# Attention phase: PSUM banks redistributed between the score tiles and the row-maximum tiles, with per-head exponentials and a single two-bank max reduction per query tile

A Trainium2 kernel in raw Bass, reviewed for correctness before it was run.

## The reference

~~~python
import numpy as np
import jax
import jax.numpy as jnp
def _softmax(x, axis=-1):
    return jax.nn.softmax(x, axis=axis)
def _gelu(x):
    return jax.nn.gelu(x, approximate=True)
def _silu(x):
    return jax.nn.silu(x)
def _sigmoid(x):
    return jax.nn.sigmoid(x)
def _layernorm(x, axis=-1, eps=1e-05):
    m = jnp.mean(x, axis=axis, keepdims=True)
    v = jnp.var(x, axis=axis, keepdims=True)
    return (x - m) / jnp.sqrt(v + eps)
def _scatter_add(tgt, idx, src, axis=0):
    return tgt.at[idx].add(src)
def _segment_sum(src, seg, n):
    return jax.ops.segment_sum(src, seg, n)
kernel_name = 'mk_prb_d1_jaxref_r8_9a3f7e'
def setup_inputs(seed: int=0):
    np.random.seed(seed)
    _w = jnp.asarray
    def _L0_attn_setup():
        import jax, jax.numpy as jnp
        import numpy as np
        B, S, E, H = (4, 256, 128, 16)
        D = E // H
        def _split_heads(x):
            b, s, _ = x.shape
            return x.reshape(b, s, H, D).transpose(0, 2, 1, 3)
        key = jax.random.key(seed)
        ks = jax.random.split(key, 6)
        scale = 1.0 / np.sqrt(E)
        return {'inputs': jax.random.normal(ks[0], (B, S, E), dtype=jnp.float32), 'Wq': jax.random.normal(ks[1], (E, E), dtype=jnp.float32) * scale, 'bq': jnp.zeros((E,), dtype=jnp.float32), 'Wk': jax.random.normal(ks[2], (E, E), dtype=jnp.float32) * scale, 'bk': jnp.zeros((E,), dtype=jnp.float32), 'Wv': jax.random.normal(ks[3], (E, E), dtype=jnp.float32) * scale, 'bv': jnp.zeros((E,), dtype=jnp.float32), 'Wo': jax.random.normal(ks[4], (E, E), dtype=jnp.float32) * scale, 'bo': jnp.zeros((E,), dtype=jnp.float32)}
    _L0_attn_in = _L0_attn_setup()
    def _L0_ffn_setup():
        import jax, jax.numpy as jnp
        import numpy as np
        TOP_K = 2
        key = jax.random.key(seed)
        k0, k1, k2, k3, k4 = jax.random.split(key, 5)
        B, S, D, H, E = (4, 256, 128, 256, 8)
        x = jax.random.normal(k0, (B, S, D), dtype=jnp.float32)
        router_w = jax.random.normal(k1, (E, D), dtype=jnp.float32) * D ** (-0.5)
        w_gate = jax.random.normal(k2, (E, D, H), dtype=jnp.float32) * D ** (-0.5)
        w_up = jax.random.normal(k3, (E, D, H), dtype=jnp.float32) * D ** (-0.5)
        w_down = jax.random.normal(k4, (E, H, D), dtype=jnp.float32) * H ** (-0.5)
        return {'x': x, 'router_w': router_w, 'w_gate': w_gate, 'w_up': w_up, 'w_down': w_down}
    _L0_ffn_in = _L0_ffn_setup()
    _d = {'L0_attn_inputs': _L0_attn_in['inputs'], 'L0_attn_Wq': _L0_attn_in['Wq'], 'L0_attn_bq': _L0_attn_in['bq'], 'L0_attn_Wk': _L0_attn_in['Wk'], 'L0_attn_bk': _L0_attn_in['bk'], 'L0_attn_Wv': _L0_attn_in['Wv'], 'L0_attn_bv': _L0_attn_in['bv'], 'L0_attn_Wo': _L0_attn_in['Wo'], 'L0_attn_bo': _L0_attn_in['bo'], 'L0_ffn_router_w': _L0_ffn_in['router_w'], 'L0_ffn_w_gate': _L0_ffn_in['w_gate'], 'L0_ffn_w_up': _L0_ffn_in['w_up'], 'L0_ffn_w_down': _L0_ffn_in['w_down']}
    _x0 = _d['L0_attn_inputs']
    _d['L0_attn_inputs'] = jax.random.normal(jax.random.fold_in(jax.random.key(seed), 1), (4, 1024, 128), dtype=_x0.dtype)
    del _x0
    return _d
def reference(L0_attn_inputs, L0_attn_Wq, L0_attn_bq, L0_attn_Wk, L0_attn_bk, L0_attn_Wv, L0_attn_bv, L0_attn_Wo, L0_attn_bo, L0_ffn_router_w, L0_ffn_w_gate, L0_ffn_w_up, L0_ffn_w_down):
    def _L0_attn_ref(inputs, Wq, bq, Wk, bk, Wv, bv, Wo, bo):
        import jax, jax.numpy as jnp
        import numpy as np
        B, S, E, H = (4, 256, 128, 16)
        D = E // H
        def _split_heads(x):
            b, s, _ = x.shape
            return x.reshape(b, s, H, D).transpose(0, 2, 1, 3)
        q = _split_heads(inputs @ Wq + bq)
        k = _split_heads(inputs @ Wk + bk)
        v = _split_heads(inputs @ Wv + bv)
        inv_sqrt_d = jnp.float32(1.0) / jnp.sqrt(jnp.float32(D))
        scores = jnp.einsum('bhqd,bhkd->bhqk', q, k) * inv_sqrt_d
        weights = jax.nn.softmax(scores, axis=-1)
        attn = jnp.einsum('bhqk,bhkd->bhqd', weights, v)
        attn = attn.transpose(0, 2, 1, 3).reshape(inputs.shape[0], -1, E)
        return attn @ Wo + bo
    def _L0_ffn_ref(x, router_w, w_gate, w_up, w_down):
        import jax, jax.numpy as jnp
        import numpy as np
        TOP_K = 2
        B, S, D = x.shape
        E = router_w.shape[0]
        xt = x.reshape(-1, D)
        logits = xt @ router_w.T
        topk_vals, topk_idx = jax.lax.top_k(logits, TOP_K)
        g = jax.nn.sigmoid(topk_vals)
        g = g / (g.sum(axis=-1, keepdims=True) + 1e-10)
        out = jnp.zeros_like(xt)
        for e in range(E):
            ge = jnp.sum(jnp.where(topk_idx == e, g, jnp.zeros_like(g)), axis=-1)
            h = jax.nn.silu(xt @ w_gate[e]) * (xt @ w_up[e])
            out = out + ge[:, None] * (h @ w_down[e])
        return out.reshape(B, S, D)
    x = L0_attn_inputs
    xn = _layernorm(x, axis=-1)
    x = x + _L0_attn_ref(xn, L0_attn_Wq, L0_attn_bq, L0_attn_Wk, L0_attn_bk, L0_attn_Wv, L0_attn_bv, L0_attn_Wo, L0_attn_bo) + _L0_ffn_ref(xn, L0_ffn_router_w, L0_ffn_w_gate, L0_ffn_w_up, L0_ffn_w_down)
    return x
_drawn_inputs = setup_inputs
def setup_inputs(seed=0):
    import zlib
    import numpy as np
    out = dict(_drawn_inputs(seed))
    spreads = {'L0_attn_bq': (0.0, 0.8),
     'L0_attn_bk': (0.0, 0.8),
     'L0_attn_bv': (0.0, 0.1),
     'L0_attn_bo': (0.0, 0.1)}
    factors = {}
    for name, (base, spread) in spreads.items():
        noise = np.random.default_rng([zlib.crc32(name.encode()), seed]).standard_normal(out[name].shape)
        drawn = base * np.exp(spread * noise) if base else spread * noise
        out[name] = jnp.asarray(drawn.astype(out[name].dtype))
    for name, factor in factors.items():
        out[name] = (out[name] * factor).astype(out[name].dtype)
    return out
~~~

## The kernel before

This version passed the check below.

~~~python
from contextlib import ExitStack
import numpy as np
import concourse.bass as bass
from concourse import mybir
F32 = mybir.dt.float32
BF16 = mybir.dt.bfloat16
ALU = mybir.AluOpType
ACT = mybir.ActivationFunctionType
AX = mybir.AxisListType
P = 128
B, S, E = 4, 1024, 128
H = 16
D = E // H
NE = 8
F = 256
T = B * S
NT = T // P
CH = 512
NC = T // CH
TPC = CH // P
HG = 4
NG = B * H // HG
NH = 2 * NG
KT = S // P
PARTS = 3
ROWS = PARTS * PARTS * D
SHIFT = 96
KX = SHIFT
KS = SHIFT + PARTS
NBUF = 3
SCALE = float(np.float32(1.0) / np.sqrt(np.float32(D)))
EPS = 1e-5
BIG = 1.7e38
LOADS = 16 * (PARTS + PARTS * PARTS)
def build(nc, x, Wq, bq, Wk, bk, Wv, bv, Wo, bo, router_w, w_gate, w_up, w_down, out):
    ctx = ExitStack()
    with ctx:
        ctx.enter_context(nc.allow_non_contiguous_dma(reason="bias columns"))
        def sb(name, shape, dt=F32):
            return ctx.enter_context(nc.sbuf_tensor(name, shape, dt))
        def sem(name):
            return ctx.enter_context(nc.semaphore(name))
        def dram(name, shape, dt):
            return nc.dram_tensor(name, shape, dt).ap()
        parts_dram = [dram(f"{z}_parts", [B, HG, 2, PARTS, D * HG, CH], BF16) for z in "qk"]
        gates_dram = dram("gates", [NE, T], F32)
        shift_dram = dram("shift", [2, PARTS, HG * TPC, P], BF16)
        x_ffn = sb("x_ffn", [P, T])
        x_all = x_ffn[:, :].rearrange("p (n e) -> p n e", e=E)
        xnT_attn = sb("xnT_attn", [P, T])
        attn_all = xnT_attn[:, :].rearrange("p (n q c) -> p n q c", n=NH, q=TPC)
        v_all = sb("v_all", [P, B, HG, KT, HG * D])
        w_gu = sb("w_gu", [P, 2, NE, F])
        probs = w_gu[:, :, :, :].rearrange("p a b c -> p (a b c)").rearrange(
            "p (u a h q) -> p u a h q", u=2, a=2, h=2)
        w_dn = sb("w_dn", [P, NE, F // P, E])
        wq_in, wk_in, wv, wo = (sb(n, [P, E]) for n in ("wq_in", "wk_in", "wv", "wo"))
        wqk = sb("wqk", [P, 2, E])
        bqk = sb("bqk", [P, 2])
        bq_in = sb("bq_in", [P, 1])
        bo_col = sb("bo_col", [P, 1])
        bv_row = sb("bv_row", [P, E])
        rw_in = sb("rw_in", [NE, E])
        rwT = sb("rwT", [P, NE])
        ident = sb("ident", [P, P])
        rank = sb("rank", [P, NE])
        zero = sb("zero", [P, 1])
        stats = sb("stats", [P, NT, 6])
        mom = sb("mom", [P, 5, NT])
        xn = sb("xn", [P, 2, TPC, E])
        xnT_st = sb("xnT_st", [P, 2, CH])
        lg = sb("lg", [P, NT, NE])
        gm = sb("gm", [P, 8, 2, NT])
        gate_en = sb("gate_en", [P, NE, NT])
        gate_T = sb("gate_T", [P, 2, P])
        gate_bc = sb("gate_bc", [P, 4, 2, CH])
        silu = sb("silu", [P, 2, CH])
        hu = sb("hu", [P, 2, CH])
        hid = sb("hid", [P, 4, CH])
        gt = hid[:, :, :].rearrange("p a t -> p (a t)")[:, 0:6 * NT * NE].rearrange("p (k n e) -> p k n e", k=6, e=NE)
        qk_f = sb("qk_f", [P, 2, CH])
        qk_r = sb("qk_r", [P, 2, CH])
        qk_p = sb("qk_p", [P, 2, 2, PARTS, CH], BF16)
        qk_buf = sb("qk_buf", [P, NBUF, 2, 2, HG, CH], BF16)
        q_sb = [qk_buf[:, s, 0] for s in range(NBUF)]
        k_sb = [qk_buf[:, s, 1] for s in range(NBUF)]
        vx = [sb(f"vx{s}", [P, KT, HG, 32]) for s in range(NBUF)]
        mx = sb("mx", [P, 2, HG * TPC, 2])
        mneg = sb("mneg", [P, 2, HG * TPC])
        m_parts = sb("m_parts", [HG * TPC, 2, PARTS, P], BF16)
        m_rest = sb("m_rest", [HG * TPC, 2, P])
        oT = xn[:, :, :, :].rearrange("p s j e -> p s (j e)")
        recip = sb("recip", [P, 2, HG * TPC])
        late = [qk_buf[:, s].rearrange("p z a h q -> p (z a h q)").bitcast(F32) for s in range(NBUF)]
        def late_tile(s, k):
            return late[s][:, k * CH:(k + 1) * CH]
        ps = ctx.enter_context(nc.psum_tensor("ps", [P, 8, CH], F32))
        x_t = x.rearrange("b (m p) e -> p (b m) e", p=P)
        out_c = out.rearrange("b (a q p) e -> (b a) p q e", a=2, q=TPC)
        x_c = x.rearrange("b (a q p) e -> (b a) p q e", a=2, q=TPC)
        def sems(name, n=2):
            return [sem(f"{name}{k}") for k in range(n)]
        x_in, proj_in, small_in, ffn_in = sems("x_in", 4), sem("proj_in"), sem("small_in"), sem("ffn_in")
        ident_step, const_step, stat_done, mom_step = (sem(n) for n in ("ident_step", "const_step", "stat_done", "mom_step"))
        var_ready, std_ready, rw_T, rw_ready = (sem(n) for n in ("var_ready", "std_ready", "rw_T", "rw_ready"))
        xn_ready, xn_T, xnT_st_ready, xnT_ready = (sems(n) for n in ("xn_ready", "xn_T", "xnT_st_ready", "xnT_ready"))
        v_ps, v_ready = sems("v_ps"), sems("v_ready")
        gexp_in, gexp_out, gate_ready, gate_Tps = (sem(n) for n in ("gexp_in", "gexp_out", "gate_ready", "gate_Tps"))
        gate_Tsb, gate_stored, gate_in = sem("gate_Tsb"), sem("gate_stored"), sems("gate_in", 4)
        gu_ready, silu_ready, hu_ready = (sems(n) for n in ("gu_ready", "silu_ready", "hu_ready"))
        hid_ready, down_done, ffn_ready = sems("hid_ready", 4), sems("down_done", 4), sems("ffn_ready")
        qk_ps, qk_f_ready, parts_ready, split_step = sems("qk_ps"), sems("qk_f_ready"), sems("parts_ready"), sem("split_step")
        parts_stored, qk_in = sems("parts_stored"), sems("qk_in", NBUF)
        rows_const, vx_const, vx_ready = sem("rows_const"), sem("vx_const"), sem("vx_ready")
        scores_ready, exp_done, pv_done = sem("scores_ready"), sem("exp_done"), sem("pv_done")
        x_ready, max_done, mneg_ready, m_T = (sem(n) for n in ("x_ready", "max_done", "mneg_ready", "m_T"))
        m_hi, m_read, m_mid, m_rest2, m_split = (sem(n) for n in ("m_hi", "m_read", "m_mid", "m_rest2", "m_split"))
        m_stored, m_in = sem("m_stored"), sem("m_in")
        o_out, o_T, recip_ready, attn_ready = (sem(n) for n in ("o_out", "o_T", "recip_ready", "attn_ready"))
        a_staged, a_T, a_sb, a_proj, y_T_in, y_T, y_ready = (sems(n) for n in (
            "a_staged", "a_T", "a_sb", "a_proj", "y_T_in", "y_T", "y_ready"))
        x2_in, y_out = sems("x2_in"), sems("y_out")
        def group(i, c):
            return 3 * i + c // 2
        def buf(c):
            return (c // 2) % NBUF
        def turn(i, c):
            return i + c // 2 // NBUF
        def over_halves(eng, step):
            for c in range(2):
                step(0, c, c)
            with eng.Fori(0, (NH - 8) // 6) as i:
                for c in range(2, 8):
                    step(i, c, None)
            for c in range(NH - 6, NH):
                step(0, c, c)
        block = ctx.enter_context(nc.Block())
        @block.sync
        def _(sp):
            for k in range(4):
                n = NT // 4
                sp.dma_start(x_all[:, k * n:(k + 1) * n, :], x_t[:, k * n:(k + 1) * n, :]).then_inc(x_in[k], 16)
            sp.dma_start(wv[:, :], Wv).then_inc(proj_in, 16)
            sp.dma_start(wq_in[:, :], Wq).then_inc(proj_in, 16)
            sp.dma_start(wk_in[:, :], Wk).then_inc(proj_in, 16)
            sp.dma_start(wo[:, :], Wo).then_inc(proj_in, 16)
            sp.dma_start(rw_in[:, :], router_w).then_inc(small_in, 16)
            sp.dma_start(bv_row[:, :], bv.rearrange("(a e) -> a e", a=1).broadcast_to([P, E])).then_inc(small_in, 16)
            sp.dma_start(bo_col[:, :], bo.rearrange("(e a) -> e a", a=1)).then_inc(small_in, 16)
            for g in range(HG):
                for col, b_dram in ((bq_in[:, 0:1], bq), (bqk[:, 1:2], bk)):
                    for d in range(D):
                        r = g * 32 + d * HG
                        src = b_dram.rearrange("(g h d a) -> g d h a", g=HG, h=HG, a=1)[g, d]
                        sp.dma_start(col[r:r + HG, :], src).then_inc(small_in, 16)
            sp.dma_start(w_gu[:, 0, :, :], w_gate.rearrange("e d f -> d e f")).then_inc(ffn_in, 16)
            sp.dma_start(w_gu[:, 1, :, :], w_up.rearrange("e d f -> d e f")).then_inc(ffn_in, 16)
            sp.dma_start(w_dn[:, :, :, :].rearrange("p e k d -> p (e k) d"),
                         w_down.rearrange("e (k p) d -> p (e k) d", p=P)).then_inc(ffn_in, 16)
            sp.wait_ge(gate_Tsb, 1)
            sp.dma_start(gates_dram.rearrange("(k e) (n t) -> (e n) k t", k=2, t=P), gate_T[:, :, :]).then_inc(gate_stored, 16)
            sp.wait_ge(gate_stored, 16)
            def load_gates(c, r):
                sp.dma_start(gate_bc[:, r, :, :],
                             gates_dram[2 * r:2 * r + 2, bass.ds(c * CH, CH)].rearrange("(a e) t -> a e t", a=1)
                             .broadcast_to([P, 2, CH])).then_inc(gate_in[r], 16)
            def serve_chunk(i, s, more):
                c = 2 * i + s
                if more:
                    for r in range(4):
                        sp.wait_ge(hid_ready[3], 4 * c + r + 1)
                        load_gates(c + 1, r)
                for z in range(2):
                    sp.wait_ge(parts_ready[z], c + 1)
                    for k in range(PARTS):
                        sp.dma_start(parts_dram[z][bass.ds(i, 1), :, s, k].rearrange("b g r t -> (b g) r t"),
                                     qk_p[:, s, z, k, :]).then_inc(parts_stored[s], 16)
            for r in range(4):
                load_gates(0, r)
            with sp.Fori(0, NC // 2 - 1) as i:
                for s in range(2):
                    serve_chunk(i, s, True)
            serve_chunk(NC // 2 - 1, 0, True)
            serve_chunk(NC // 2 - 1, 1, False)
            for s in range(2):
                sp.wait_ge(parts_stored[s], 16 * 2 * PARTS * (NC // 2))
            def load_group(g, s):
                k_src = parts_dram[1].rearrange("b g a k (d h) t -> (b g) (k d) a (h t)", h=HG)[bass.ds(g, 1)] \
                    .rearrange("g r a t -> (g r) a t")
                for copy in range(PARTS):
                    r = copy * PARTS * D
                    sp.dma_start(k_sb[s][r:r + PARTS * D].rearrange("r a h t -> r a (h t)"), k_src).then_inc(qk_in[s], 16)
                for part in range(PARTS):
                    q_src = parts_dram[0].rearrange("b g a k (d h) t -> (b g) k d a (h t)", h=HG)[bass.ds(g, 1), part] \
                        .rearrange("g r a t -> (g r) a t")
                    for copy in range(PARTS):
                        r = (part * PARTS + copy) * D
                        sp.dma_start(q_sb[s][r:r + D].rearrange("r a h t -> r a (h t)"), q_src).then_inc(qk_in[s], 16)
            sp.wait_ge(rows_const, 4 * NBUF)
            for g in range(NBUF):
                load_group(g, g)
            def shift_rows(i, c):
                n = 6 * i + c
                sp.wait_ge(m_split, n + 1)
                sp.dma_start(shift_dram[c % 2].rearrange("k a t -> a k t"), m_parts[:, c % 2]).then_inc(m_stored, 16)
                sp.wait_ge(m_stored, 16 * n + 16)
                sp.dma_start(q_sb[buf(c)][SHIFT:SHIFT + PARTS, c % 2].rearrange("r h q -> r (h q)"),
                               shift_dram[c % 2].rearrange("k a t -> k (a t)")).then_inc(m_in, 16)
            sp.wait_ge(qk_in[0], LOADS)
            shift_rows(0, 0)
            def step(i, c, n):
                if c % 2 == 0 and c >= 2 and (n is None or n + 4 < NH):
                    sp.wait_ge(scores_ready, 32 * group(i, c))
                    load_group(group(i, c + 4), buf(c + 4))
                if n is None or n + 1 < NH:
                    shift_rows(i, c + 1)
            over_halves(sp, step)
            sp.wait_ge(attn_ready, NH)
            for s in range(2):
                sp.dma_start(late_tile(s, 3).rearrange("p (q e) -> p q e", e=E), x_c[s]).then_inc(x2_in[s], 16)
            with sp.Fori(0, NC // 2 - 1) as i:
                for s in range(2):
                    sp.wait_ge(y_ready[s], i + 1)
                    sp.dma_start(out_c[bass.ds(2 * i + s, 1)].rearrange("c p q e -> (c p) q e"),
                                 late_tile(2, s).rearrange("p (q e) -> p q e", e=E)).then_inc(y_out[s], 16)
                    sp.dma_start(late_tile(s, 3).rearrange("p (q e) -> p q e", e=E),
                                 x_c[bass.ds(2 * i + s + 2, 1)].rearrange("c p q e -> (c p) q e")).then_inc(x2_in[s], 16)
            for s in range(2):
                sp.wait_ge(y_ready[s], NC // 2)
                sp.dma_start(out_c[NC - 2 + s], late_tile(2, s).rearrange("p (q e) -> p q e", e=E)).then_inc(y_out[s], 16)
            for s in range(2):
                sp.wait_ge(y_out[s], 16 * (NC // 2))
        @block.gpsimd
        def _(pool):
            pool.memset(ident[:, :], 0.0).then_inc(ident_step, 1)
            pool.memset(zero[:, :], 0.0).then_inc(ident_step, 1)
            pool.wait_ge(ident_step, 2)
            pool.affine_select(out=ident[:, :], in_=ident[:, :], compare_op=ALU.not_equal, fill=1.0, base=0,
                               pattern=[[-1, P]], channel_multiplier=1).then_inc(ident_step, 1)
            pool.wait_ge(ident_step, 3)
            def copy(to, of, shape):
                zero_bc = zero[:, :] if len(shape) == 1 else zero[:, :].rearrange("p (a b) -> p a b", a=1) \
                    if len(shape) == 2 else zero[:, :].rearrange("p (a b c) -> p a b c", a=1, b=1)
                return pool.tensor_tensor(to, of, zero_bc.broadcast_to([P, *shape]), ALU.add)
            with pool.Fori(0, NC // 2) as i:
                for s in range(2):
                    pool.wait_ge(xnT_st_ready[s], i + 1)
                    copy(xnT_attn[:, bass.ds((2 * i + s) * CH, CH)], xnT_st[:, s, :], [CH]).then_inc(xnT_ready[s], 1)
            def fill_v(g, s):
                copy(vx[s][:, :, :, 0:D],
                                 v_all[:, :, :, :, :].rearrange("p b g k (h d) -> p (b g) k h d", d=D)[:, bass.ds(g, 1)]
                     .rearrange("p a k h d -> p (a k) h d"), [KT, HG, D]).then_inc(vx_ready, 1)
            for s in range(2):
                pool.wait_ge(xnT_ready[s], NC // 2)
            steps = 0
            for s in range(NBUF):
                for rows, z, value in ((slice(64, 96), 0, 0.0), (slice(64, 96), 1, 0.0),
                                       (slice(96, 128), 0, 0.0), (slice(96, 128), 1, 1.0)):
                    if steps:
                        pool.wait_ge(rows_const, steps)
                    pool.memset(qk_buf[rows, s, z], value).then_inc(rows_const, 1)
                    steps += 1
            pool.wait_ge(rows_const, steps)
            for s in range(NBUF):
                pool.memset(vx[s][:, :, :, D + 1:32], 0.0)
                pool.memset(vx[s][:, :, :, D:D + 1], 1.0).then_inc(vx_const, 1)
            for s in range(2):
                pool.wait_ge(v_ready[s], NC // 2)
            pool.wait_ge(vx_const, NBUF)
            for g in range(NBUF):
                fill_v(g, g)
            with pool.Fori(0, NC // 2) as i:
                for s in range(2):
                    for z in range(2):
                        m = 4 * (4 * i + 2 * s + z)
                        part = qk_p[:, s, z]
                        pool.wait_ge(qk_f_ready[z], 2 * i + s + 1)
                        pool.wait_ge(parts_stored[s], 16 * 2 * PARTS * i)
                        copy(part[:, 0], qk_f[:, z], [CH]).then_inc(split_step, 1)
                        pool.wait_ge(split_step, m + 1)
                        pool.tensor_tensor(qk_r[:, 0], qk_f[:, z], part[:, 0], ALU.subtract).then_inc(split_step, 1)
                        pool.wait_ge(split_step, m + 2)
                        copy(part[:, 1], qk_r[:, 0], [CH]).then_inc(split_step, 1)
                        pool.wait_ge(split_step, m + 3)
                        pool.tensor_tensor(qk_r[:, 1], qk_r[:, 0], part[:, 1], ALU.subtract).then_inc(split_step, 1)
                        pool.wait_ge(split_step, m + 4)
                        copy(part[:, 2], qk_r[:, 1], [CH]).then_inc(parts_ready[z], 1)
            def step(i, c, n):
                if c % 2 == 0 and c >= 2 and (n is None or n + 4 < NH):
                    pool.wait_ge(pv_done, 16 * group(i, c))
                    fill_v(group(i, c + 4), buf(c + 4))
            over_halves(pool, step)
        @block.scalar
        def _(act):
            act.wait_ge(var_ready, 1)
            act.activation(mom[:, 4, :], mom[:, 3, :], ACT.Sqrt).then_inc(std_ready, 1)
            act.wait_ge(rw_T, 1)
            act.activation(rwT[:, :], ps[:, 6, 0:NE], ACT.Copy).then_inc(rw_ready, 1)
            with act.Fori(0, NC // 2) as i:
                for s in range(2):
                    act.wait_ge(xn_T[s], i + 1)
                    act.wait_ge(v_ps[s], i)
                    act.wait_ge(xnT_ready[s], i)
                    act.activation(xnT_st[:, s, :], ps[:, s, :], ACT.Copy).then_inc(xnT_st_ready[s], 1)
            act.wait_ge(gexp_in, 1)
            act.activation(gm[:, 2], gm[:, 1], ACT.Exp).then_inc(gexp_out, 1)
            act.wait_ge(gate_Tps, 1)
            act.activation(gate_T[:, :, :], ps[:, 6, 0:2 * P].rearrange("p (k t) -> p k t", k=2), ACT.Copy).then_inc(gate_Tsb, 1)
            with act.Fori(0, NC // 2) as i:
                for s in range(2):
                    c = 2 * i + s
                    for j in range(16):
                        k = j % 2
                        act.wait_ge(gu_ready[k], 8 * c + j // 2 + 1)
                        act.wait_ge(hu_ready[k], 8 * c + j // 2)
                        act.activation(silu[:, k, :], ps[:, k, :], ACT.Silu).then_inc(silu_ready[k], 1)
                    for z in range(2):
                        act.wait_ge(qk_ps[z], c + 1)
                        act.wait_ge(parts_ready[z], c)
                        act.activation(qk_f[:, z, :], ps[:, 6 + z, :], ACT.Identity, bias=bqk[:, z:z + 1],
                                       scale=SCALE if z == 0 else 1.0).then_inc(qk_f_ready[z], 1)
                    act.wait_ge(down_done[3], 4 * c + 4)
                    act.activation(x_ffn[:, bass.ds(c * CH, CH)], ps[:, 4 + s, :], ACT.Copy).then_inc(ffn_ready[s], 1)
            def step(i, c, n):
                for kt in range(KT):
                    u = 8 * (6 * i + c) + kt
                    for pair in range(2):
                        act.wait_ge(scores_ready, 2 * u + pair + 1)
                        if pair == 0 and (n is None or u >= 2):
                            act.wait_ge(pv_done, u - 1)
                        act.activation(probs[:, kt % 2, pair], ps[:, 2 * pair:2 * pair + 2, :], ACT.Exp).then_inc(exp_done, 1)
                    if kt == 0 and (n is None or n >= 1):
                        evacuate(i, c - 1, n is None or n >= 3)
            def evacuate(i, c, reused):
                n = 6 * i + c
                act.wait_ge(pv_done, 8 * n + 8)
                if reused:
                    act.wait_ge(o_T, n - 1)
                act.activation(oT[:, c % 2, :], ps[:, 6, :], ACT.Copy).then_inc(o_out, 1)
            over_halves(act, step)
            evacuate(0, NH - 1, True)
            with act.Fori(0, NC // 2) as i:
                for s in range(2):
                    act.wait_ge(a_T[s], i + 1)
                    act.wait_ge(a_proj[s], i)
                    act.activation(late_tile(s, 1), ps[:, s, :], ACT.Copy).then_inc(a_sb[s], 1)
        @block.vector
        def _(dve):
            step_no = [0]
            def then(ins):
                step_no[0] += 1
                ins.then_inc(mom_step, 1)
                dve.wait_ge(mom_step, step_no[0])
            dve.memset(rank[:, :], 0.0).then_inc(const_step, 1)
            dve.wait_ge(const_step, 1)
            for e in range(NE):
                dve.memset(rank[:, e:e + 1], float(NE - e)).then_inc(const_step, 1)
            for k in range(4):
                dve.wait_ge(x_in[k], 16)
                with dve.Fori(k * NT // 4, (k + 1) * NT // 4) as n:
                    dve.bn_stats(stats[:, bass.ds(n, 1), :].rearrange("p a s -> p (a s)"),
                                 x_all[:, bass.ds(n, 1), :].rearrange("p a e -> p (a e)")).then_inc(stat_done, 1)
            dve.wait_ge(stat_done, NT)
            mean_e, m2_e, mean_o, m2_o = (stats[:, :, k] for k in (1, 2, 4, 5))
            then(dve.tensor_tensor(mom[:, 0, :], mean_e, mean_o, ALU.add))
            then(dve.tensor_scalar(mom[:, 0, :], mom[:, 0, :], 0.5, None, ALU.mult))
            then(dve.tensor_tensor(mom[:, 1, :], mean_e, mean_o, ALU.subtract))
            then(dve.scalar_tensor_tensor(mom[:, 1, :], mom[:, 1, :], 0.25, mom[:, 1, :], ALU.mult, ALU.mult))
            then(dve.tensor_tensor(mom[:, 2, :], m2_e, m2_o, ALU.add))
            then(dve.scalar_tensor_tensor(mom[:, 2, :], mom[:, 2, :], 1.0 / E, mom[:, 1, :], ALU.mult, ALU.add))
            dve.tensor_scalar(mom[:, 3, :], mom[:, 2, :], EPS, None, ALU.add).then_inc(var_ready, 1)
            dve.wait_ge(std_ready, 1)
            then(dve.reciprocal(mom[:, 1, :], mom[:, 4, :]))
            dve.wait_ge(proj_in, 64)
            for z, w in enumerate((wq_in, wk_in)):
                dve.tensor_copy(wqk[:, z, :].rearrange("p (g d h) -> p g d h", g=HG, d=D),
                                w[:, :].rearrange("p (g h d) -> p g d h", g=HG, h=HG)).then_inc(const_step, 1)
            dve.wait_ge(small_in, 16 * (3 + 2 * HG * D))
            dve.tensor_scalar(bqk[:, 0:1], bq_in[:, :], SCALE, None, ALU.mult).then_inc(const_step, 1)
            with dve.Fori(0, NC // 2) as i:
                for s in range(2):
                    dve.wait_ge(xn_T[s], i)
                    for j in range(TPC):
                        n = (2 * i + s) * TPC + j
                        ins = dve.tensor_scalar(xn[:, s, j, :], x_all[:, bass.ds(n, 1), :].rearrange("p a e -> p (a e)"),
                                                mom[:, 0, bass.ds(n, 1)], mom[:, 1, bass.ds(n, 1)],
                                                ALU.subtract, ALU.mult)
                    ins.then_inc(xn_ready[s], 1)
                for s in range(2):
                    c = 2 * i + s
                    dve.wait_ge(v_ps[s], i + 1)
                    dve.tensor_copy(lg[:, bass.ds(c * TPC, TPC), :],
                                    ps[:, 4 + s, 0:TPC * NE].rearrange("p (j e) -> p j e", e=NE))
                    dve.tensor_tensor(v_all[:, bass.ds(i, 1), :, s * TPC:(s + 1) * TPC, :]
                                      .rearrange("p b g k c -> p (b k) g c"),
                                      ps[:, 2 + s, :].rearrange("p (k g c) -> p k g c", k=TPC, g=HG),
                                      bv_row[:, :].rearrange("p (a g c) -> p a g c", a=1, g=HG)
                                      .broadcast_to([P, TPC, HG, HG * D]), ALU.add).then_inc(v_ready[s], 1)
            for s in range(2):
                dve.wait_ge(v_ready[s], NC // 2)
            dve.wait_ge(const_step, NE + 1)
            rank_bc = rank[:, :].rearrange("p (a e) -> p a e", a=1).broadcast_to([P, NT, NE])
            def bc(v):
                return v.rearrange("p (n a) -> p n a", a=1).broadcast_to([P, NT, NE])
            def largest(logits, k):
                then(dve.tensor_reduce(gm[:, 0, k, :], logits, AX.X, ALU.max))
                then(dve.tensor_tensor(gt[:, 0], logits, bc(gm[:, 0, k, :]), ALU.is_equal))
                then(dve.tensor_tensor(gt[:, 0], gt[:, 0], rank_bc, ALU.mult))
                then(dve.tensor_reduce(gm[:, 7, k, :], gt[:, 0], AX.X, ALU.max))
                then(dve.tensor_tensor(gt[:, 1 + k], rank_bc, bc(gm[:, 7, k, :]), ALU.is_equal))
            largest(lg[:, :, :], 0)
            then(dve.tensor_scalar(gt[:, 3], gt[:, 1], -2.0 * BIG, BIG, ALU.mult, ALU.add))
            then(dve.tensor_tensor(gt[:, 3], gt[:, 3], lg[:, :, :], ALU.min))
            largest(gt[:, 3], 1)
            dve.tensor_scalar(gm[:, 1], gm[:, 0], -1.0, 80.0, ALU.mult, ALU.min).then_inc(gexp_in, 1)
            dve.wait_ge(gexp_out, 1)
            then(dve.tensor_scalar(gm[:, 3], gm[:, 2], 1.0, None, ALU.add))
            then(dve.reciprocal(gm[:, 4], gm[:, 3]))
            then(dve.tensor_tensor(gm[:, 5, 0, :], gm[:, 4, 0, :], gm[:, 4, 1, :], ALU.add))
            then(dve.tensor_scalar(gm[:, 5, 0, :], gm[:, 5, 0, :], 1e-10, None, ALU.add))
            then(dve.reciprocal(gm[:, 5, 1, :], gm[:, 5, 0, :]))
            for k in range(2):
                then(dve.tensor_tensor(gm[:, 6, k, :], gm[:, 4, k, :], gm[:, 5, 1, :], ALU.mult))
            for k in range(2):
                then(dve.tensor_tensor(gt[:, 4 + k], gt[:, 1 + k], bc(gm[:, 6, k, :]), ALU.mult))
            dve.tensor_tensor(gate_en[:, :, :].rearrange("p e n -> p n e"), gt[:, 4], gt[:, 5], ALU.add).then_inc(gate_ready, 1)
            with dve.Fori(0, NC // 2) as i:
                for s in range(2):
                    c = 2 * i + s
                    for j in range(16):
                        k, r, e = j % 2, j // 4, (j // 2) % 2
                        dve.wait_ge(silu_ready[k], 8 * c + j // 2 + 1)
                        dve.tensor_tensor(hu[:, k, :], silu[:, k, :], ps[:, 2 + k, :], ALU.mult).then_inc(hu_ready[k], 1)
                        if j % 4 == 0:
                            dve.wait_ge(gate_in[r], 16 * c + 16)
                        dve.wait_ge(hu_ready[k], 8 * c + j // 2 + 1)
                        dve.wait_ge(down_done[j % 4], 4 * c + j // 4)
                        dve.tensor_tensor(hid[:, j % 4, :], hu[:, k, :], gate_bc[:, r, e, :], ALU.mult).then_inc(hid_ready[j % 4], 1)
            def maxima(i, c, kt):
                n = 6 * i + c
                for j in range(4 * kt, 4 * kt + 4):
                    dve.wait_ge(x_ready, 32 * n + j + 1)
                    dve.tensor_reduce(mx[:, c % 2, j // 2, j % 2:j % 2 + 1], ps[:, 4 + j % 2, :], AX.X, ALU.max).then_inc(max_done, 1)
            def negate(i, c, reused):
                n = 6 * i + c
                dve.wait_ge(max_done, 32 * n + 32)
                if reused:
                    dve.wait_ge(m_T, n - 1)
                dve.tensor_reduce(mneg[:, c % 2, :], mx[:, c % 2, :, :], AX.X, ALU.max, negate=True).then_inc(mneg_ready, 1)
            def split_max(i, c, reused):
                n, k = 6 * i + c, c % 2
                src = ps[0:HG * TPC, 7, 0:P]
                dve.wait_ge(m_T, n + 1)
                if reused:
                    dve.wait_ge(m_stored, 16 * n - 16)
                dve.tensor_copy(m_parts[:, k, 0], src).then_inc(m_hi, 1)
                dve.wait_ge(m_hi, n + 1)
                dve.tensor_tensor(m_rest[:, 0], src, m_parts[:, k, 0], ALU.subtract).then_inc(m_read, 1)
                dve.wait_ge(m_read, n + 1)
                dve.tensor_copy(m_parts[:, k, 1], m_rest[:, 0]).then_inc(m_mid, 1)
                dve.wait_ge(m_mid, n + 1)
                dve.tensor_tensor(m_rest[:, 1], m_rest[:, 0], m_parts[:, k, 1], ALU.subtract).then_inc(m_rest2, 1)
                dve.wait_ge(m_rest2, n + 1)
                dve.tensor_copy(m_parts[:, k, 2], m_rest[:, 1]).then_inc(m_split, 1)
            def divide(i, c):
                n = 6 * i + c
                o = ps[:, 7, :].rearrange("p (a c) -> p a c", c=32)
                dve.wait_ge(o_T, n + 1)
                dve.reciprocal(recip[:, c % 2, :], o[:, :, D:D + 1].rearrange("p a c -> p (a c)")).then_inc(recip_ready, 1)
                dve.wait_ge(recip_ready, n + 1)
                dve.tensor_tensor(attn_all[:, bass.ds(n, 1), :, :].rearrange("p n q (h d) -> p (n q h) d", d=D),
                                  o[:, :, 0:D],
                                  recip[:, c % 2, :].rearrange("p (a c) -> p a c", c=1).broadcast_to([P, HG * TPC, D]),
                                  ALU.mult).then_inc(attn_ready, 1)
            for c in range(2):
                for kt in range(KT):
                    maxima(0, c, kt)
                negate(0, c, False)
            split_max(0, 0, False)
            def step(i, c, n):
                for kt in range(KT):
                    if n is None or n + 2 < NH:
                        maxima(i, c + 2, kt)
                    if kt == 3 and (n is None or n + 1 < NH):
                        split_max(i, c + 1, n is None or n >= 1)
                    if kt == 6 and (n is None or n >= 1):
                        divide(i, c - 1)
                if n is None or n + 2 < NH:
                    negate(i, c + 2, True)
            over_halves(dve, step)
            divide(0, NH - 1)
            dve.wait_ge(attn_ready, NH)
            with dve.Fori(0, NC // 2) as i:
                for s in range(2):
                    dve.wait_ge(a_T[s], i)
                    for q in range(TPC):
                        ins = dve.tensor_copy(late_tile(s, 0)[:, q * E:(q + 1) * E].rearrange("p (g c) -> p g c", g=HG),
                                              xnT_attn[:, :].rearrange("p (b g a q c) -> p b a q g c", b=B, g=HG, a=2, q=TPC)
                                              [:, bass.ds(i, 1), s, q].rearrange("p b g c -> p (b g) c"))
                    ins.then_inc(a_staged[s], 1)
                for s in range(2):
                    dve.wait_ge(a_proj[s], i + 1)
                    dve.wait_ge(y_T[s], i)
                    dve.scalar_tensor_tensor(late_tile(s, 2), ps[:, 2 + s, :], bo_col[:, 0:1],
                                             x_ffn[:, bass.ds((2 * i + s) * CH, CH)], ALU.add, ALU.add).then_inc(y_T_in[s], 1)
                for s in range(2):
                    dve.wait_ge(y_T[s], i + 1)
                    dve.wait_ge(x2_in[s], 16 * i + 16)
                    dve.wait_ge(y_out[s], 16 * i)
                    dve.tensor_tensor(late_tile(2, s), ps[:, 4 + s, :], late_tile(s, 3), ALU.add).then_inc(y_ready[s], 1)
        @block.tensor
        def _(pe):
            pe.wait_ge(ident_step, 3)
            pe.wait_ge(small_in, 16 * (3 + 2 * HG * D))
            pe.transpose(ps[:, 6, 0:NE], rw_in[:, :], ident[0:NE, 0:NE]).then_inc(rw_T, 1)
            pe.wait_ge(rw_ready, 1)
            pe.wait_ge(proj_in, 64)
            with pe.Fori(0, NC // 2) as i:
                for s in range(2):
                    pe.wait_ge(xn_ready[s], i + 1)
                    pe.wait_ge(xnT_st_ready[s], i)
                    for j in range(TPC):
                        mm = pe.transpose(ps[:, s, j * P:(j + 1) * P], xn[:, s, j, :], ident[:, :])
                    mm.then_inc(xn_T[s], 1)
                for s in range(2):
                    pe.wait_ge(xnT_st_ready[s], i + 1)
                    pe.wait_ge(v_ready[s], i)
                    for j in range(TPC):
                        tok = xnT_st[:, s, j * P:(j + 1) * P]
                        pe.matmul(ps[:, 4 + s, j * NE:(j + 1) * NE], tok, rwT[:, :], start=True, stop=True)
                        mm = pe.matmul(ps[:, 2 + s, j * E:(j + 1) * E], tok, wv[:, :], start=True, stop=True)
                    mm.then_inc(v_ps[s], 1)
            pe.wait_ge(gate_ready, 1)
            for k in range(2):
                mm = pe.transpose(ps[:, 6, k * P:(k + 1) * P],
                                  gate_en[:, 4 * k:4 * k + 4, :].rearrange("p e n -> p (e n)"), ident[:, :])
            mm.then_inc(gate_Tps, 1)
            pe.wait_ge(gate_Tsb, 1)
            pe.wait_ge(ffn_in, 48)
            pe.wait_ge(const_step, NE + 4)
            for s in range(2):
                pe.wait_ge(xnT_ready[s], NC // 2)
            with pe.Fori(0, NC // 2) as i:
                for s in range(2):
                    c = 2 * i + s
                    tokens = xnT_attn[:, bass.ds(c * CH, CH)]
                    def down(j):
                        pe.wait_ge(hid_ready[j % 4], 4 * c + j // 4 + 1)
                        if j == 0:
                            pe.wait_ge(ffn_ready[s], i)
                        pe.matmul(ps[:, 4 + s, :], w_dn[:, j // 2, j % 2, :], hid[:, j % 4, :],
                                  start=(j == 0), stop=(j == 15)).then_inc(down_done[j % 4], 1)
                    def project(z):
                        pe.wait_ge(qk_f_ready[z], c)
                        pe.matmul(ps[:, 6 + z, :], wqk[:, z, :], tokens, start=True, stop=True).then_inc(qk_ps[z], 1)
                    for j in range(16):
                        k, e, f = j % 2, j // 2, (j % 2) * P
                        pe.wait_ge(hu_ready[k], 8 * c + j // 2)
                        pe.matmul(ps[:, k, :], w_gu[:, 0, e, f:f + P], tokens, start=True, stop=True)
                        pe.matmul(ps[:, 2 + k, :], w_gu[:, 1, e, f:f + P], tokens, start=True, stop=True).then_inc(gu_ready[k], 1)
                        if j >= 2:
                            down(j - 2)
                    project(0)
                    down(14)
                    project(1)
                    down(15)
            for s in range(2):
                pe.wait_ge(ffn_ready[s], NC // 2)
                pe.wait_ge(qk_f_ready[s], NC)
            pe.wait_ge(rows_const, 4 * NBUF)
            def maxima(i, c, kt):
                n, s = 6 * i + c, buf(c)
                if kt == 0 and c % 2 == 0:
                    pe.wait_ge(qk_in[s], LOADS * (turn(i, c) + 1))
                for j in range(4 * kt, 4 * kt + 4):
                    h, q, half = j // 8, j // 2 % TPC, j % 2
                    if c >= 1 or j >= 2:
                        pe.wait_ge(max_done, 32 * n + j - 1)
                    pe.matmul(ps[:, 4 + half, :], q_sb[s][0:KX, c % 2, h, q * P:(q + 1) * P], k_sb[s][0:KX, half, h, :],
                              start=True, stop=True).then_inc(x_ready, 1)
            def turn_max(i, c, first):
                n = 6 * i + c
                pe.wait_ge(mneg_ready, n + 1)
                if not first:
                    pe.wait_ge(attn_ready, n - 2)
                pe.transpose(ps[0:HG * TPC, 7, 0:P], mneg[:, c % 2, :], ident[:, :]).then_inc(m_T, 1)
            def turn_output(i, c):
                n = 6 * i + c
                pe.wait_ge(o_out, n + 1)
                if type(n) is int and n >= NH - 2:
                    pe.wait_ge(attn_ready, n)
                else:
                    pe.wait_ge(m_read, n + 3)
                for q in range(TPC):
                    mm = pe.transpose(ps[:, 7, q * P:(q + 1) * P], oT[:, c % 2, q * P:(q + 1) * P], ident[:, :])
                mm.then_inc(o_T, 1)
            def scores(i, c, kt, first):
                n, s = 6 * i + c, buf(c)
                u = 8 * n + kt
                if kt == 0:
                    pe.wait_ge(m_in, 16 * n + 16)
                for pair in range(2):
                    if not first:
                        pe.wait_ge(exp_done, 2 * u + pair - 1)
                    for h in (2 * pair, 2 * pair + 1):
                        mm = pe.matmul(ps[:, h, :], k_sb[s][0:KS, kt // 4, h, kt % 4 * P:(kt % 4 + 1) * P],
                                       q_sb[s][0:KS, c % 2, h, :], start=True, stop=True)
                    mm.then_inc(scores_ready, 1)
            def weigh(i, c, kt):
                n, s = 6 * i + c, buf(c)
                pe.wait_ge(exp_done, 2 * (8 * n + kt) + 2)
                if kt == 0:
                    if c >= 1:
                        pe.wait_ge(o_out, n)
                    if c % 2 == 0:
                        pe.wait_ge(vx_ready, group(i, c) + 1)
                for h in range(HG):
                    mm = pe.matmul(ps[32 * h:32 * h + 32, 6, :], vx[s][:, kt, h, :], probs[:, kt % 2, h // 2, h % 2, :],
                                   start=(kt == 0), stop=(kt == KT - 1))
                mm.then_inc(pv_done, 1)
            for c in range(2):
                for kt in range(KT):
                    maxima(0, c, kt)
            turn_max(0, 0, True)
            def step(i, c, n):
                for kt in range(KT):
                    scores(i, c, kt, n == 0 and kt == 0)
                    if kt >= 1:
                        weigh(i, c, kt - 1)
                    elif n is None or n >= 1:
                        weigh(i, c - 1, KT - 1)
                    if n is None or n + 2 < NH:
                        maxima(i, c + 2, kt)
                    if kt == 2 and (n is None or n + 1 < NH):
                        turn_max(i, c + 1, n is not None and n < 2)
                    if kt == 5 and (n is None or n >= 1):
                        turn_output(i, c - 1)
            over_halves(pe, step)
            weigh(0, NH - 1, KT - 1)
            turn_output(0, NH - 1)
            with pe.Fori(0, NC // 2) as i:
                for s in range(2):
                    pe.wait_ge(a_staged[s], i + 1)
                    pe.wait_ge(a_sb[s], i)
                    for q in range(TPC):
                        mm = pe.transpose(ps[:, s, q * P:(q + 1) * P], late_tile(s, 0)[:, q * P:(q + 1) * P], ident[:, :])
                    mm.then_inc(a_T[s], 1)
                for s in range(2):
                    pe.wait_ge(a_sb[s], i + 1)
                    pe.wait_ge(y_T_in[s], i)
                    pe.matmul(ps[:, 2 + s, :], wo[:, :], late_tile(s, 1), start=True, stop=True).then_inc(a_proj[s], 1)
                for s in range(2):
                    pe.wait_ge(y_T_in[s], i + 1)
                    pe.wait_ge(y_ready[s], i)
                    for q in range(TPC):
                        mm = pe.transpose(ps[:, 4 + s, q * P:(q + 1) * P], late_tile(s, 2)[:, q * P:(q + 1) * P], ident[:, :])
                    mm.then_inc(y_T[s], 1)
_INS = ["L0_attn_inputs", "L0_attn_Wq", "L0_attn_bq", "L0_attn_Wk", "L0_attn_bk", "L0_attn_Wv", "L0_attn_bv",
        "L0_attn_Wo", "L0_attn_bo", "L0_ffn_router_w", "L0_ffn_w_gate", "L0_ffn_w_up", "L0_ffn_w_down"]
def kernel(**inputs):
    import concourse.bacc as bacc
    from concourse.bass_utils import run_bass_kernel_spmd
    nc = bacc.Bacc("TRN2", target_bir_lowering=False, num_devices=1)
    arrays, args = {}, []
    for name in _INS:
        a = np.ascontiguousarray(inputs[name])
        arrays[name] = a
        args.append(nc.dram_tensor(name, a.shape, mybir.dt.from_np(a.dtype), kind="ExternalInput").ap())
    y = nc.dram_tensor("y", (B, S, E), F32, kind="ExternalOutput").ap()
    build(nc, *args, y)
    return run_bass_kernel_spmd(nc, [arrays], core_ids=[0]).results[0]["y"]
~~~

## The change

The change gives the row-maximum pass four PSUM banks (2 to 5) in two alternating pairs. Vector can then reduce a whole 1024-key row in one negated `AX.XY` reduction straight into `mneg`, and the `mx` buffer and the separate `negate` step go away. The scores shrink to two alternating banks (0 and 1), with one exponential and one semaphore increment per head. TensorE interleaves the two halves of each score step with the two maximum tiles and the weighting matmuls, so no engine waits long on another.

~~~diff
--- before.py
+++ after.py
@@ -50,10 +50,9 @@
         xnT_attn = sb("xnT_attn", [P, T])
         attn_all = xnT_attn[:, :].rearrange("p (n q c) -> p n q c", n=NH, q=TPC)
         v_all = sb("v_all", [P, B, HG, KT, HG * D])
         w_gu = sb("w_gu", [P, 2, NE, F])
-        probs = w_gu[:, :, :, :].rearrange("p a b c -> p (a b c)").rearrange(
-            "p (u a h q) -> p u a h q", u=2, a=2, h=2)
+        probs = w_gu[:, :, :, :].rearrange("p a b c -> p (a b c)").rearrange("p (u h q) -> p u h q", u=2, h=HG)
         w_dn = sb("w_dn", [P, NE, F // P, E])
         wq_in, wk_in, wv, wo = (sb(n, [P, E]) for n in ("wq_in", "wk_in", "wv", "wo"))
         wqk = sb("wqk", [P, 2, E])
         bqk = sb("bqk", [P, 2])
@@ -84,9 +83,8 @@
         qk_buf = sb("qk_buf", [P, NBUF, 2, 2, HG, CH], BF16)
         q_sb = [qk_buf[:, s, 0] for s in range(NBUF)]
         k_sb = [qk_buf[:, s, 1] for s in range(NBUF)]
         vx = [sb(f"vx{s}", [P, KT, HG, 32]) for s in range(NBUF)]
-        mx = sb("mx", [P, 2, HG * TPC, 2])
         mneg = sb("mneg", [P, 2, HG * TPC])
         m_parts = sb("m_parts", [HG * TPC, 2, PARTS, P], BF16)
         m_rest = sb("m_rest", [HG * TPC, 2, P])
         oT = xn[:, :, :, :].rearrange("p s j e -> p s (j e)")
@@ -112,9 +110,9 @@
         qk_ps, qk_f_ready, parts_ready, split_step = sems("qk_ps"), sems("qk_f_ready"), sems("parts_ready"), sem("split_step")
         parts_stored, qk_in = sems("parts_stored"), sems("qk_in", NBUF)
         rows_const, vx_const, vx_ready = sem("rows_const"), sem("vx_const"), sem("vx_ready")
         scores_ready, exp_done, pv_done = sem("scores_ready"), sem("exp_done"), sem("pv_done")
-        x_ready, max_done, mneg_ready, m_T = (sem(n) for n in ("x_ready", "max_done", "mneg_ready", "m_T"))
+        x_ready, max_done, m_T = (sem(n) for n in ("x_ready", "max_done", "m_T"))
         m_hi, m_read, m_mid, m_rest2, m_split = (sem(n) for n in ("m_hi", "m_read", "m_mid", "m_rest2", "m_split"))
         m_stored, m_in = sem("m_stored"), sem("m_in")
         o_out, o_T, recip_ready, attn_ready = (sem(n) for n in ("o_out", "o_T", "recip_ready", "attn_ready"))
         a_staged, a_T, a_sb, a_proj, y_T_in, y_T, y_ready = (sems(n) for n in (
@@ -209,9 +207,9 @@
             sp.wait_ge(qk_in[0], LOADS)
             shift_rows(0, 0)
             def step(i, c, n):
                 if c % 2 == 0 and c >= 2 and (n is None or n + 4 < NH):
-                    sp.wait_ge(scores_ready, 32 * group(i, c))
+                    sp.wait_ge(scores_ready, 8 * KT * group(i, c))
                     load_group(group(i, c + 4), buf(c + 4))
                 if n is None or n + 1 < NH:
                     shift_rows(i, c + 1)
             over_halves(sp, step)
@@ -322,14 +320,14 @@
                     act.wait_ge(down_done[3], 4 * c + 4)
                     act.activation(x_ffn[:, bass.ds(c * CH, CH)], ps[:, 4 + s, :], ACT.Copy).then_inc(ffn_ready[s], 1)
             def step(i, c, n):
                 for kt in range(KT):
-                    u = 8 * (6 * i + c) + kt
-                    for pair in range(2):
-                        act.wait_ge(scores_ready, 2 * u + pair + 1)
-                        if pair == 0 and (n is None or u >= 2):
+                    u = KT * (6 * i + c) + kt
+                    for h in range(HG):
+                        act.wait_ge(scores_ready, 4 * u + h + 1)
+                        if h == 0 and (n is None or u >= 2):
                             act.wait_ge(pv_done, u - 1)
-                        act.activation(probs[:, kt % 2, pair], ps[:, 2 * pair:2 * pair + 2, :], ACT.Exp).then_inc(exp_done, 1)
+                        act.activation(probs[:, kt % 2, h], ps[:, h % 2, :], ACT.Exp).then_inc(exp_done, 1)
                     if kt == 0 and (n is None or n >= 1):
                         evacuate(i, c - 1, n is None or n >= 3)
             def evacuate(i, c, reused):
                 n = 6 * i + c
@@ -435,19 +433,16 @@
                             dve.wait_ge(gate_in[r], 16 * c + 16)
                         dve.wait_ge(hu_ready[k], 8 * c + j // 2 + 1)
                         dve.wait_ge(down_done[j % 4], 4 * c + j // 4)
                         dve.tensor_tensor(hid[:, j % 4, :], hu[:, k, :], gate_bc[:, r, e, :], ALU.mult).then_inc(hid_ready[j % 4], 1)
-            def maxima(i, c, kt):
+            def maxima(i, c, kt, reused=True):
                 n = 6 * i + c
-                for j in range(4 * kt, 4 * kt + 4):
-                    dve.wait_ge(x_ready, 32 * n + j + 1)
-                    dve.tensor_reduce(mx[:, c % 2, j // 2, j % 2:j % 2 + 1], ps[:, 4 + j % 2, :], AX.X, ALU.max).then_inc(max_done, 1)
-            def negate(i, c, reused):
-                n = 6 * i + c
-                dve.wait_ge(max_done, 32 * n + 32)
-                if reused:
+                if kt == 0 and reused:
                     dve.wait_ge(m_T, n - 1)
-                dve.tensor_reduce(mneg[:, c % 2, :], mx[:, c % 2, :, :], AX.X, ALU.max, negate=True).then_inc(mneg_ready, 1)
+                for r in (2 * kt, 2 * kt + 1):
+                    dve.wait_ge(x_ready, 16 * n + r + 1)
+                    dve.tensor_reduce(mneg[:, c % 2, r:r + 1], ps[:, 2 + 2 * (r % 2):4 + 2 * (r % 2), :], AX.XY, ALU.max,
+                                      negate=True).then_inc(max_done, 1)
             def split_max(i, c, reused):
                 n, k = 6 * i + c, c % 2
                 src = ps[0:HG * TPC, 7, 0:P]
                 dve.wait_ge(m_T, n + 1)
@@ -473,10 +468,9 @@
                                   recip[:, c % 2, :].rearrange("p (a c) -> p a c", c=1).broadcast_to([P, HG * TPC, D]),
                                   ALU.mult).then_inc(attn_ready, 1)
             for c in range(2):
                 for kt in range(KT):
-                    maxima(0, c, kt)
-                negate(0, c, False)
+                    maxima(0, c, kt, False)
             split_max(0, 0, False)
             def step(i, c, n):
                 for kt in range(KT):
                     if n is None or n + 2 < NH:
@@ -484,10 +478,8 @@
                     if kt == 3 and (n is None or n + 1 < NH):
                         split_max(i, c + 1, n is None or n >= 1)
                     if kt == 6 and (n is None or n >= 1):
                         divide(i, c - 1)
-                if n is None or n + 2 < NH:
-                    negate(i, c + 2, True)
             over_halves(dve, step)
             divide(0, NH - 1)
             dve.wait_ge(attn_ready, NH)
             with dve.Fori(0, NC // 2) as i:
@@ -567,21 +559,22 @@
             for s in range(2):
                 pe.wait_ge(ffn_ready[s], NC // 2)
                 pe.wait_ge(qk_f_ready[s], NC)
             pe.wait_ge(rows_const, 4 * NBUF)
-            def maxima(i, c, kt):
+            def maxima(i, c, r):
                 n, s = 6 * i + c, buf(c)
-                if kt == 0 and c % 2 == 0:
+                if r == 0 and c % 2 == 0:
                     pe.wait_ge(qk_in[s], LOADS * (turn(i, c) + 1))
-                for j in range(4 * kt, 4 * kt + 4):
-                    h, q, half = j // 8, j // 2 % TPC, j % 2
-                    if c >= 1 or j >= 2:
-                        pe.wait_ge(max_done, 32 * n + j - 1)
-                    pe.matmul(ps[:, 4 + half, :], q_sb[s][0:KX, c % 2, h, q * P:(q + 1) * P], k_sb[s][0:KX, half, h, :],
-                              start=True, stop=True).then_inc(x_ready, 1)
+                h, q = r // TPC, r % TPC
+                if c >= 1 or r >= 2:
+                    pe.wait_ge(max_done, 16 * n + r - 1)
+                for half in range(2):
+                    mm = pe.matmul(ps[:, 2 + 2 * (r % 2) + half, :], q_sb[s][0:KX, c % 2, h, q * P:(q + 1) * P],
+                                   k_sb[s][0:KX, half, h, :], start=True, stop=True)
+                mm.then_inc(x_ready, 1)
             def turn_max(i, c, first):
                 n = 6 * i + c
-                pe.wait_ge(mneg_ready, n + 1)
+                pe.wait_ge(max_done, 16 * n + 16)
                 if not first:
                     pe.wait_ge(attn_ready, n - 2)
                 pe.transpose(ps[0:HG * TPC, 7, 0:P], mneg[:, c % 2, :], ident[:, :]).then_inc(m_T, 1)
             def turn_output(i, c):
@@ -593,45 +586,47 @@
                     pe.wait_ge(m_read, n + 3)
                 for q in range(TPC):
                     mm = pe.transpose(ps[:, 7, q * P:(q + 1) * P], oT[:, c % 2, q * P:(q + 1) * P], ident[:, :])
                 mm.then_inc(o_T, 1)
-            def scores(i, c, kt, first):
+            def scores(i, c, kt, h, first):
                 n, s = 6 * i + c, buf(c)
-                u = 8 * n + kt
-                if kt == 0:
+                if kt == 0 and h == 0:
                     pe.wait_ge(m_in, 16 * n + 16)
-                for pair in range(2):
-                    if not first:
-                        pe.wait_ge(exp_done, 2 * u + pair - 1)
-                    for h in (2 * pair, 2 * pair + 1):
-                        mm = pe.matmul(ps[:, h, :], k_sb[s][0:KS, kt // 4, h, kt % 4 * P:(kt % 4 + 1) * P],
-                                       q_sb[s][0:KS, c % 2, h, :], start=True, stop=True)
-                    mm.then_inc(scores_ready, 1)
+                if not first:
+                    pe.wait_ge(exp_done, 4 * (KT * n + kt) + h - 1)
+                pe.matmul(ps[:, h % 2, :], k_sb[s][0:KS, kt // 4, h, kt % 4 * P:(kt % 4 + 1) * P],
+                          q_sb[s][0:KS, c % 2, h, :], start=True, stop=True).then_inc(scores_ready, 1)
             def weigh(i, c, kt):
                 n, s = 6 * i + c, buf(c)
-                pe.wait_ge(exp_done, 2 * (8 * n + kt) + 2)
+                pe.wait_ge(exp_done, 4 * (KT * n + kt) + 4)
                 if kt == 0:
                     if c >= 1:
                         pe.wait_ge(o_out, n)
                     if c % 2 == 0:
                         pe.wait_ge(vx_ready, group(i, c) + 1)
                 for h in range(HG):
-                    mm = pe.matmul(ps[32 * h:32 * h + 32, 6, :], vx[s][:, kt, h, :], probs[:, kt % 2, h // 2, h % 2, :],
+                    mm = pe.matmul(ps[32 * h:32 * h + 32, 6, :], vx[s][:, kt, h, :], probs[:, kt % 2, h, :],
                                    start=(kt == 0), stop=(kt == KT - 1))
                 mm.then_inc(pv_done, 1)
             for c in range(2):
                 for kt in range(KT):
-                    maxima(0, c, kt)
+                    for r in (2 * kt, 2 * kt + 1):
+                        maxima(0, c, r)
             turn_max(0, 0, True)
             def step(i, c, n):
                 for kt in range(KT):
-                    scores(i, c, kt, n == 0 and kt == 0)
+                    for h in range(2):
+                        scores(i, c, kt, h, n == 0 and kt == 0)
+                    if n is None or n + 2 < NH:
+                        maxima(i, c + 2, 2 * kt)
                     if kt >= 1:
                         weigh(i, c, kt - 1)
                     elif n is None or n >= 1:
                         weigh(i, c - 1, KT - 1)
+                    for h in range(2, HG):
+                        scores(i, c, kt, h, False)
                     if n is None or n + 2 < NH:
-                        maxima(i, c + 2, kt)
+                        maxima(i, c + 2, 2 * kt + 1)
                     if kt == 2 and (n is None or n + 1 < NH):
                         turn_max(i, c + 1, n is not None and n < 2)
                     if kt == 5 and (n is None or n >= 1):
                         turn_output(i, c - 1)
~~~

## The check

The check is the build for the chip, then a run in the instruction-level simulator with its race detector on. The run must end, and the outputs must be finite and agree with the reference within bounds. The ways it can end:

A. it passes
B. a data race: two accesses to the same memory (SBUF, PSUM or DRAM) that nothing orders, a PSUM bank conflict among them
C. a semaphore race: a wait that different increments can meet, or an increment or clear that is not ordered with a wait and can change what the wait sees
D. deadlock or hang: instructions wait on each other for ever, whether the build finds the cycle, the simulator stops, or the run times out
E. NaN or inf turns up in an output or on the way
F. wrong values: finite, but they differ from the reference by more than the check allows
G. a read of memory that was never written or still holds another tile's data, or an access out of bounds
H. the build refuses the kernel: no space, an operand or instruction that the hardware rules do not allow, or a check of the builder such as low-precision accumulation
I. the chip stops the program with an error

## The review, before the run

**Score banks 0 and 1 (TensorE writes, Scalar reads).** Number the score tiles U = 4(8n+kt)+h, with bank U%2.
- The bank's previous tile is U-2, whose exponential brings `exp_done` to U-1. `pe.wait_ge(exp_done, 4 * (KT * n + kt) + h - 1)` waits for exactly that.
- `first` skips the wait only for U=0 and U=1; h=2 and h=3 pass `False`.
- Scalar waits `scores_ready >= 4 * u + h + 1`, and there is one increment per matmul.
- The FFN's last reads of banks 0 to 3 are ordered through `silu_ready`, `hu_ready` and `hid_ready` before `down(14)` and `down(15)`.

**Maximum banks 2 to 5 (TensorE writes, Vector reads).** Row r uses the pair 2+2(r%2).
- The previous user is row r-2, which ends at `max_done` = 16n+r-1, the value waited on. At r=0 that is 16n-1, row 14 of the previous half, which has the same parity.
- Rows 0 and 1 of half 0 skip it. Banks 4 and 5 are covered by `ffn_ready[s] >= NC // 2`, and banks 2 and 3 by the `hid_ready` chain.
- `x_ready` sits on the second matmul of the pair. The Trainium skill's "PSUM — Partial Sum Buffer" says matmuls complete in program order, so both banks are full when Vector reads.
- No bank is shared by two engines at once: Vector reads one pair while TensorE fills the other.

**`mneg`.** Vector now writes its columns throughout the step.
- Slot c%2 was last read by `turn_max` of half n-2, which brings `m_T` to n-1. `if kt == 0 and reused: dve.wait_ge(m_T, n - 1)` covers it, and in-order Vector execution covers the later rows.
- In step n, Vector fills half n+2 while TensorE transposes half n+1, in the other slot.
- `turn_max` waits `max_done >= 16n+16`, so all 16 columns are written. Column r = 4h+q matches the old j//2.

**`probs`.** 2·4·512 = 4096 elements per partition, equal to `w_gu`. Scalar's wait `pv_done >= u-1` frees the slot of u-2. `weigh` waits for `exp_done` of 4u+4, all four heads.

**Counts elsewhere.** Each half now gives 32 `scores_ready` increments, so a group gives 64. `8 * KT * group(i, c)` agrees. `pv_done` stays at 8 per half, so Pool's 16 per group holds. `mx` and `mneg_ready` have no remaining users.

**Deadlock, step n.**
- Scores h0 and h1 need `exp_done` from the previous key tile.
- `weigh(u-1)` needs the h3 exponential of u-1, whose score was issued at the end of the previous kt.
- Scores h2 and h3 need exponentials h0 and h1 of u, and those need only `weigh(u-2)`, already issued.
- `evacuate` at kt=0 follows all four exponentials and waits for `weigh(c-1, 7)`, which TensorE issues before h2.
- `turn_max(n+1)` at kt=2 uses maxima finished in step n-1 and `attn_ready >= n-1`, from step n-1's `divide`.
- Vector's `split_max` at kt=3 follows rows 6 and 7, which TensorE issues after `turn_max`.
- `turn_output` at kt=5 needs `m_read >= n+2`, which that `split_max` supplied.
- Vector's new `m_T >= n+1` wait at kt=0 was met by `turn_max(n)` in step n-1, or by `turn_max(0, 0, True)` for n=0.
- No cycle appears in the first halves, the six-half loop or the last six.

**Bank 7.** `turn_max(n+1)` still follows `split_max(n)`, because the scores of half n wait on `m_in`.

**Shapes and numerics.** `ps[:, 2 + 2 * (r % 2):4 + 2 * (r % 2), :]` is [128, 2, 512], reduced to [128, 1] in fp32. It is a maximum over the same 1024 values, so the shift is unchanged. The Trainium skill's "Advanced Engine Details and Errata" allows one instruction to read several PSUM banks, and the old exponential already did so.

**Least trusted place.** The `AX.XY` reduction with `negate=True` into a [P, 1] slice is the one operand form not used before. The old code used `negate` with `AX.X`, and used a [P, 1] output, so it should build.

Chances: A 90, B 2, C 1, D 2, E 1, F 1, G 1, H 2, I 0.

Forecast: A

## The result

The version passed the check.

## Why

The check passed, so no fault needs explaining. What follows is the ordering read from the code. NH is 32, KT is 8, and each half has 16 maximum rows and 32 score tiles.

**Score banks 0 and 1.** Number the tiles U = 4(8n+kt)+h, using bank U%2. Before writing U, TensorE waits `pe.wait_ge(exp_done, 4 * (KT * n + kt) + h - 1)`, which is U-1 increments. That covers the exponential of U-2, the bank's last reader. `h - 2` would admit the write while that reader may still run, which is a race (not run).

**Maximum pairs 2–3 and 4–5.** Row r takes the pair chosen by r%2. `pe.wait_ge(max_done, 16 * n + r - 1)` covers row r-2, or row 14 or 15 of the half before. The two matmuls share one increment, `mm.then_inc(x_ready, 1)`, placed on the second. With the increment on the first, Vector could start before the upper 512 keys were written (not run).

**`mneg`.** Its columns are now written during a whole step. In step n Vector fills half n+2 and TensorE transposes half n+1, so the slots differ. The slot's earlier reader, `turn_max` of half n, is covered by `dve.wait_ge(m_T, n - 1)`, where that n is the half being filled. TensorE also issues that transpose before row 0 of half n+2, so the `x_ready` wait points the same way. Whether the detector would accept that alone is not run.

**Buffer reload.** A half now gives 32 score increments, a group 64. `sp.wait_ge(scores_ready, 8 * KT * group(i, c))` therefore means that every earlier group has been scored. The old factor of 32 would, for group 1, have been satisfied after half 0. The reload could then overwrite buffer 0 while half 1 still needed it (not run).

**Progress.** TensorE issues scores h0 and h1, one maximum row, the weighting of the previous key tile, scores h2 and h3, then the second row. Each wait is met by work earlier in these orders. Besides its own score tile, the exponential of h0 waits for `pv_done >= u-1`, the weighting of key tile u-2.

One tight point is the maximum's transpose:
- In Vector's order, `split_max` comes after rows 6 and 7 and before row 8.
- In TensorE's order, `turn_max` at `kt == 2` comes after row 5.
- With `turn_max` at `kt == 5` it would follow rows 10 and 11. TensorE would wait at row 10 for Vector to reduce row 8, while Vector, held in `split_max` before row 8, would wait for `m_T`. That is a deadlock (not run).

**The end.** In the last two steps the maxima are left out. In step 31, `turn_output` of half 30 waits `attn_ready >= 30`, which `divide` of half 29 gives in step 30.

**Values.** The reduction takes the maximum over the same 1024 scores and negates it, column r = 4h+q as before. The shift should be unchanged, and the outputs agreed with the reference.

**Not settled.** The pass does not show which waits are needed and which are spare, and no speed is shown.

## On a chip

A simulator pass does not show the chip's timing or whether the new split of banks is faster; nothing shown measures it. The skill page on PSUM says a collision in a bank and quadrant raises an error and can corrupt data. By the code's waits Scalar, Vector and TensorE never meet in one of banks 0 to 5 in this phase, but no chip run is shown.

## The review in hindsight

The forecast was right. The deciding step was the renumbering: it counted score tiles as U and maximum rows as 16n+r, then checked each wait against the last reader of that bank. It also carried the doubled increment count to the sync queue, with "`8 * KT * group(i, c)` agrees", the remote place most easily left behind.

Two parts are thinner than the rest. "No cycle appears in the first halves, the six-half loop or the last six" is stated without working the last two steps, where the maxima vanish and `turn_output` switches to an `attn_ready` wait. Those counts do hold. The deadlock section also shows that `turn_max` comes early enough but not by how much. Placing it three key tiles later would close a cycle with `split_max`.

The place it trusted least, `AX.XY` with `negate=True`, was a fair choice. It was the one operand form with no precedent in the version that had passed, and the build accepted it.

## What to carry to other kernels

When a change alters how many increments one unit of work gives, renumber the work and recheck every wait on that semaphore, including waits on engines and queues the change hardly touches. When PSUM banks are shared out anew, find the last reader of each bank, across the phase before as well, and the wait that covers it. When one increment stands for several matmuls, check that it sits on the last: the PSUM skill page says matmuls complete in program order. When two in-order engines feed each other, write both orders side by side and count how far one instruction could move before they wait on each other.
